# A change to a kernel

A Trainium2 kernel in raw Bass. Each change is traced through the code before it is run; then its result is given, and at the end why.

## The inputs

From the reference program:

~~~python
kernel_name = 'mk_gnn_preln_d1_gnn_r16_673c24'
~~~

The reference program's inputs, by name, type and shape:

~~~text
x: float32 [1024, 512]
src: int32 [16384]
dst: int32 [16384]
L0_gnn_cond: float32 [16, 256, 512]
L0_gnn_bn_w: float32 [512]
L0_gnn_bn_b: float32 [512]
L0_gnn_gcn_in_w: float32 [512, 512]
L0_gnn_gcn_in_b: float32 [512]
L0_gnn_gcn_out_w: float32 [512, 512]
L0_gnn_gcn_out_b: float32 [512]
L0_gnn_Wq: float32 [4, 512, 512]
L0_gnn_Wk: float32 [4, 512, 512]
L0_gnn_Wv: float32 [4, 512, 512]
L0_gnn_Wo: float32 [4, 512, 512]
L0_gnn_ln2_w: float32 [4, 512]
L0_gnn_ln2_b: float32 [4, 512]
L0_gnn_ln3_w: float32 [4, 512]
L0_gnn_ln3_b: float32 [4, 512]
L0_gnn_geglu_w: float32 [4, 512, 4096]
L0_gnn_geglu_b: float32 [4, 4096]
L0_gnn_ffo_w: float32 [4, 2048, 512]
L0_gnn_ffo_b: float32 [4, 512]
~~~

## The kernel

This version passes the check below. Parts that the changes do not touch are left out, as marked.

~~~python
import concourse.bass as bass
from concourse import mybir
from contextlib import ExitStack
def gnn_preln_kernel(
    nc: bass.Bass,
    x: bass.AP,
    src: bass.AP,
    dst: bass.AP,
    condT: bass.AP,
    pieces: bass.AP,
    cols: bass.AP,
    rows: bass.AP,
    out: bass.AP,
):
# ... lines 15 to 22 left out
    P = 128
    N, D = x.shape
    NT, KC = N // P, D // P
# ... lines 26 to 28 left out
    E = src.shape[0] * src.shape[1]
    CHUNKS = E // P
# ... lines 31 to 43 left out
    FIRST_ORDER = (0, 1, 2, 3, 8, 9, 4, 5, 6, 7)
    COL = {"bn_w": 0, "bn_b": 4, "ln2_w": 8, "ln2_b": 24, "ln3_w": 40, "ln3_b": 56, "geglu_b": 72}
    EPS = 1e-5
    FLUSHES = 3
    FLUSH = (CHUNKS + NT - 1) // FLUSHES
    SLOTS = CHUNKS + NT
    RING = 8
    HEAVY, PICKS = 1024.0, 32
    G_FIRST, G_STEP = 15, 14
# ... lines 53 to 61 stand in the diff
    with ExitStack() as ctx:
        def sb(name, shape, dt, where=ctx):
            return where.enter_context(nc.sbuf_tensor(name, shape, dt))
        def sem(name):
            return ctx.enter_context(nc.semaphore(name))
        stage = sb("stage", [P, 2, 1024], f32)
        o_full = sb("o_full", [P, PAIRS, P], f32)
        full = sb("full", [P, 2, D], f32)
        bias_row = sb("bias_row", [P, D], f32)
        cols_sb = sb("cols_sb", [P, cols.shape[1]], f32)
# ... lines 72 to 77 stand in the diff
        rstd = sb("rstd", [P, 1], f32)
        nmx = sb("nmx", [P, 2], f32)
        rsum = sb("rsum", [P, 2], f32)
        rinv = sb("rinv", [P, 2], f32)
        deg = sb("deg", [P, NT], f32)
        dinv = sb("dinv", [P, NT], f32)
        bn = sb("bn", [P, 8], f32)
        x_stats = sb("x_stats", [P, NT, 6], f32)
        x_mv = sb("x_mv", [P, NT, 2], f32)
        x_veps = sb("x_veps", [P, NT], f32)
        x_rstd = sb("x_rstd", [P, NT], f32)
        index = sb("index", [P, 1], f32)
        need = sb("need", [P, 1], f32)
        rows_sum = sb("rows_sum", [P, NT], f32)
        heavy = sb("heavy", [P, NT], f16)
        seat = sb("seat", [P, NT], f32)
        seats = sb("seats", [P, PICKS], f32)
        steps = sb("steps", [P, 32], f32)
        stairs = sb("stairs", [P, 33], f32)
        x_nm = sb("x_nm", [P, NT], f32)
        first_c = sb("first_c", [P, 1], f32)
        start_c = sb("start_c", [P, NT], f32)
        def overlay(*uses):
            made = []
            for use in uses:
                with ExitStack() as where:
                    made.append([sb(*one, where) for one in use])
            big = max(sum(size(one) for one in use) for use in uses)
            ctx.enter_context(nc.sbuf_tensor(f"room_of_{uses[0][0][0]}", [P, big], mybir.dt.int8))
            return made
# ... lines 108 to 112 left out
        (oT_hi, oT_lo), (z2_b, z2_c), (sums_s,) = overlay(
# ... lines 114 to 116 left out
        (h,), (oh_s, oh_d, iota0, iota1, shift, minus, before, ones16, ind, ge, per_col, need_row), (_, raw0) = overlay(
            [("h", [P, NT, D], f32)],
            [("oh_s", [P, RING, P], f16), ("oh_d", [P, RING, HALF], f16), ("iota0", [P, SLOTS + 1], f16),
# ... lines 120 to 122 left out
            [("over_h", [P, 2, 1024], f32), ("raw0", [P, 2, 1024], f32)])
        (w_hi,), (_, dig_h, xs_a) = overlay(
            [("w_hi", [P, 4, KC, D], f32r)],
            [("over_wq_hi", [P, KC, D], f32), ("dig_h", [P, NT, HALF], f32), ("xs_a", [P, NT // 2, D], f32)])
# ... lines 127 to 134 stand in the diff
        (at_lo,), (counts,), (z1, x1), (v_hi, v_lo), (wg_hi, wg_lo), (hs_lo, pick1, lo_c1, xs_c1) = overlay(
            [("at_lo", [P, NT, N], f32r)],
            [("counts", [P, NT, N], f32)],
            [("z1", [P, NT, D], f32), ("x1", [P, NT, D], f32)],
# ... lines 139 to 142 left out
        (x0T,), (oh_s2, oh_d2), (at16,), (kT_hi, kT_lo, pT, xT2_hi), (wf_hi, wf_lo) = overlay(
            [("x0T", [P, KC, N], f32)],
            [("oh_s2", [P, RING, P], f16), ("oh_d2", [P, RING, HALF], f16)],
# ... lines 146 to 149 left out
        (d_low, d_high), (xs_hi,), (pe_, pn, z2, xT2_lo), (f0_hi, f0_lo) = overlay(
            [("d_low", [P, CHUNKS, 32], f16), ("d_high", [P, 32, CHUNKS], f16)],
# ... lines 152 to 155 left out
        (xs_lo,), (z3,), (f1_hi, f1_lo) = overlay(
# ... lines 157 to 159 left out
        (ends_i, low_i, pay, d5, chunk, lane, srt, bank_i), (pick0, lo_c0, xs_c0, later, ones_u), (
            qbd_hi, qbd_lo), (gel, ff) = overlay(
            [("ends_i", [P, 2, CHUNKS], i32), ("low_i", [P, CHUNKS], i32), ("pay", [P, 2, CHUNKS], f32),
             ("d5", [P, 2, CHUNKS], f16), ("chunk", [P, CHUNKS], f32),
             ("lane", [P, CHUNKS], f32), ("srt", [P, 4, SLOTS], f32), ("bank_i", [P, SLOTS], i32)],
# ... lines 165 to 177 left out
        d5_i = dig_l[:, 1, 0:2 * CHUNKS].bitcast(i32).rearrange("p (a n) -> p a n", a=2)
        blk_i = dig_l[:, 2, 0:CHUNKS].bitcast(i32)
        def halves(ap):
            return ap.rearrange("p (n two) -> p n two", two=2)
        def y_place(k):
            return x1[:, 2 * k:2 * k + 2, :].rearrange("p a n -> p (a n)")
        pay_word, lane_of = pay[:, 0, :], pay[:, 1, :]
# ... lines 185 to 192 stand in the diff
        def stairs_by_scalar(c):
            return sum(not stair_by_vector(n) for n in range(c + 1))
        def ring_of(j):
            return (oh_s, oh_d) if j % (2 * RING) < RING else (oh_s2, oh_d2)
# ... lines 197 to 216 left out
        pos, chunk_up = ps[:, 7, 0:CHUNKS], ps[:, 7, CHUNKS:2 * CHUNKS]
# ... lines 218 to 230 left out
        ends_ok, ind_ok, d5_ok, pay_ok = sem("ends_ok"), sem("ind_ok"), sem("d5_ok"), sem("pay_ok")
        col_mm, col_ok, upto_ok, n_mm, need_ok = (sem("col_mm"), sem("col_ok"), sem("upto_ok"), sem("n_mm"),
                                                  sem("need_ok"))
        strip_ok, a_acc = sem("strip_ok"), sem("a_acc")
# ... lines 235 to 241 stand in the diff
        rs, first_rs = sem("rs"), sem("first_rs")
        x_ln, x_rs, x1_ok, x_end_ok = sem("x_ln"), sem("x_rs"), sem("x1_ok"), sem("x_end_ok")
        x0_ok, x0_far, res_ok, x0_mm, x0T_ok = sem("x0_ok"), sem("x0_far"), sem("res_ok"), sem("x0_mm"), sem("x0T_ok")
        bn_ok, bnf_ok, y_far, y_hi, y_lo = sem("bn_ok"), sem("y_far"), sem("bnf_ok"), sem("y_hi"), sem("y_lo")
        c_hi, c_lo, c_near = sem("c_hi"), sem("c_lo"), sem("c_near")
        oh_ok, sign_ok, oh_used, a_hi, a_lo = sem("oh_ok"), sem("sign_ok"), sem("oh_used"), sem("a_hi"), sem("a_lo")
        a_digit, a_low, a_dec = sem("a_digit"), sem("a_low"), sem("a_dec")
        agg_half = sem("agg_half")
        deg_mm, deg_ok, dinv_ok = sem("deg_mm"), sem("deg_ok"), sem("dinv_ok")
        g_mm, xs_ok, xs_hi_ok, xs_lo_ok, agg_mm, gcn_ok = (
            sem("g_mm"), sem("xs_ok"), sem("xs_hi_ok"), sem("xs_lo_ok"), sem("agg_mm"), sem("gcn_ok"))
        w_hi_ok, w_ok = sem("w_hi_ok"), sem("w_ok")
# ... lines 254 to 282 left out
        def attn_place(part, which, half):
            return (w_hi, w_lo)[part][:, which, 2 * half:2 * half + 2, :].rearrange("p k n -> p (k n)")
# ... lines 285 to 332 left out
        def _(sp):
# ... lines 334 to 340 left out
            def piece(n, slot, first=False):
                if not first:
                    sp.wait_ge(w_ok, n - 1)
                sp.dma_start(stage[:, slot, :], pieces[FIRST_ORDER[n]]).then_inc(stage_in[slot], 16)
# ... lines 345 to 347 left out
                piece(n, n % 2)
            for n in range(4, 6):
                piece(n, n % 2)
# ... lines 351 to 356 stand in the diff
            sp.wait_ge(picked, 3)
            sp.dma_start(pick_s, bits(pick0[:, :, :].rearrange("p t n -> p (t n)"))).then_inc(low_out, 16)
            sp.dma_start(low_s, bits(lo_c0[0:PICKS, :])).then_inc(low_out, 16)
            sp.wait_ge(w_ok, FIRST_PIECES)
# ... lines 361 to 366 left out
            def counts_back(n):
                s = TAIL_ORDER[2 * n]
                sp.dma_start(bits(at_hi[:, s:s + 2, :].rearrange("p t n -> p (t n)")), at_s[:, s * N:(s + 2) * N])\
                    .then_inc(at_in[n], 16)
            def layer(l, last=False):
                wait_apart(sp, w_ok, FIRST_PIECES + PIECES * l)
# ... lines 373 to 377 left out
                def load_piece(r, at):
                    sp.wait_ge(w_ok, FIRST_PIECES + PIECES * l + r - 1)
# ... lines 380 to 384 left out
                def load_set(q, c):
                    r = set_piece(q, c)
                    place = stage[:, r % 2, :].rearrange("p (b k n) -> p b k n", b=4, k=2)
                    sp.wait_ge(w_ok, FIRST_PIECES + PIECES * l + r - 1)
                    for v in range(2):
                        part = pieces[bass.ds(FIRST_PIECES + PIECES * l + 4 * q - 1, 2)]                            .rearrange("r p (k v n) -> p r k v n", k=2, v=2)[:, :, :, v, c * P:(c + 1) * P]
                        for row in range(2):
                            sp.dma_start(place[:, (1 + row, 3 * row)[v]], part[:, row]).then_inc(set_in[c], 16)
# ... lines 393 to 403 left out
                sp.wait_ge(w_ok, FIRST_PIECES + PIECES * l + DOWN_PIECE[MG - 1] + 1)
# ... lines 405 to 422 left out
            sp.wait_ge(w_ok, FIRST_PIECES + PIECES * L)
            for half, buf in enumerate((xs_a, xs_b)):
# ... lines 425 to 435 left out
        def _(pool):
# ... lines 437 to 444 left out
            pool.iota(iota0[:, :], pattern=[[1, SLOTS + 1]], base=0, channel_multiplier=0,
# ... lines 446 to 451 left out
                      allow_small_or_imprecise_dtypes=True).then_inc(steps_ok, 1)
            pool.memset(shift[:, :], SHIFT).then_inc(const_ok, 1)
            pool.memset(minus[:, :], MINUS).then_inc(const_ok, 1)
# ... lines 455 to 460 stand in the diff
            def w_low(n, slot, hi, lo):
                pool.wait_ge(w_hi_ok, n + 1)
                pool.tensor_tensor(lo, stage[:, slot, :], bits(hi), ALU.subtract).then_inc(w_ok, 1)
            pool.wait_ge(d5_ok, 1)
            pool.wait_ge(iota_ok, 1)
            pool.tensor_tensor(d_low[:, :, :], d5[:, 0, :].unsqueeze(2).broadcast_to([P, CHUNKS, 32]),
                               iota0[:, 0:32].unsqueeze(1).broadcast_to([P, CHUNKS, 32]),
                               ALU.subtract).then_inc(d_low_ok, 1)
            for half in range(2):
                part = slice(half * NT // 2, (half + 1) * NT // 2)
                pool.wait_ge(x_ln, NT * half + NT)
                pool.tensor_scalar(x_veps[:, part], x_mv[:, part, 1], EPS, None, ALU.add).then_inc(x_rs, 1)
# ... lines 473 to 475 left out
                pool.tensor_tensor(x_nm[:, part], x_mv[:, part, 0], x_rstd[:, part], ALU.mult).then_inc(x_rs, 1)
                pool.wait_ge(x_rs, 4 * half + 3)
                pool.tensor_scalar(x_nm[:, part], x_nm[:, part], -1.0, None, ALU.mult).then_inc(x_rs, 1)
                if half == 0:
                    w_low(0, 0, attn_place(0, 0, 0), attn_place(1, 0, 0))
            pool.wait_ge(b_ln, 2 * KC)
            pool.tensor_scalar(x_veps[:, 0:KC], x_mv[:, 0:KC, 1], EPS, None, ALU.add).then_inc(b_rs, 1)
# ... lines 483 to 486 left out
            def zero_q():
                pool.memset(bits(qbd_hi[:, :, :, :]), 0.0).then_inc(qb_zero, 1)
                pool.memset(bits(qbd_lo[:, :, :, :]), 0.0).then_inc(qb_zero, 1)
# ... lines 490 to 495 stand in the diff
                               bits(cond_hi[0][:, 2:4, :].rearrange("p k n -> p (k n)")), ALU.subtract)\
                .then_inc(c_lo, 1)
            first_rsqrt(0)
# ... lines 499 to 501 left out
            for l in range(L):
# ... lines 503 to 535 left out
                def down_low(q):
                    r = DOWN_PIECE[q]
                    w_low(FIRST_PIECES + PIECES * l + r, r % 2, down_place(0, q), down_place(1, q))
                def ahead_low(m):
                    r = AHEAD_PIECE[m]
                    w_low(FIRST_PIECES + PIECES * l + r, r % 2, attn_place(0, m // 2, m % 2), attn_place(1, m // 2, m % 2))
                def set_low(q, c):
# ... lines 543 to 551 left out
                    if full_set:
                        pool.tensor_tensor(lo[:, A21, :], stage[:, r % 2, 0:256], bits(hi[:, A21, :]),
                                           ALU.subtract).then_inc(w_ok, 1)
                    else:
                        pool.tensor_tensor(lo[:, 3:7, :], sums_s[:, :, :], bits(hi[:, 3:7, :]),
                                           ALU.subtract).then_inc(w_ok, 1)
# ... lines 558 to 594 left out
        def _(act):
            def w_high(n, slot, place):
                wait_apart(act, stage_in[slot], 8 * n + (16 if slot == 0 else 8))
                act.activation(place, stage[:, slot, :], ACT.Copy).then_inc(w_hi_ok, 1)
# ... lines 599 to 606 left out
            for b in range(NT):
                last = act.activation(upto[:, b, :], before[:, :], ACT.Identity, scale=deg[:, b:b + 1])
            last.then_inc(upto_ok, 1)
            act.wait_ge(n_mm, 1)
            act.activation(need[0:NT, :], ps[0:NT, 1, 0:1], ACT.Copy, scale=1.0 / P, bias=(P - 1) / 2 / P)\
                .then_inc(need_ok, 1)
            act.wait_ge(need_ok, 1)
            act.activation(need[0:NT, :], need[0:NT, :], ACT.Copy, bias=ROUND).then_inc(need_ok, 1)
            act.wait_ge(need_ok, 2)
            act.activation(need_row[0:NT, :], need[0:NT, 0:1].broadcast_to([NT, P]), ACT.Copy, bias=-ROUND)\
                .then_inc(need_ok, 1)
            def d_apart(first, end):
                for v in range(first, end):
                    last = act.activation(d_high[:, v, :], d5[:, 1, :], ACT.Sign, scale=2.0, bias=steps[:, v:v + 1])
# ... lines 621 to 624 left out
            def z1_of(t):
                act.wait_ge(x_rs, 4)
                act.activation(z1[:, t, :], x1[:, t, :], ACT.Identity, scale=x_rstd[:, t:t + 1],
                               bias=x_nm[:, t:t + 1]).then_inc(x0_ok, 1)
            def x0T_of(t):
                act.wait_ge(x0_mm, t + 1)
                act.activation(x0T[:, :, t * P:(t + 1) * P],
                               ps[:, 4 + t % 4, :].rearrange("p (k n) -> p k n", n=P), ACT.Relu)\
                    .then_inc(x0T_ok, 1)
            def y_high(k):
                act.wait_ge(bn_ok, 3)
                act.activation(yT_hi[:, k, :], x0T[:, k, :], ACT.Identity, scale=bn[:, k:k + 1],
                               bias=bn[:, KC + k:KC + k + 1]).then_inc(y_hi, 1)
            def y_by_scalar(k):
                act.activation(y_place(k), x0T[:, k, :], ACT.Identity, scale=bn[:, k:k + 1],
                               bias=bn[:, KC + k:KC + k + 1]).then_inc(y_far, 1)
# ... lines 641 to 643 left out
            def xs_of_g(t):
                act.wait_ge(g_mm, t + 1)
                act.activation(xs_of(t), ps[:, 4 + t % 4, :], ACT.Identity, scale=dinv[:, t:t + 1])\
                    .then_inc(xs_ok, 1)
                xs_high(t)
            def sign(c):
                if c >= RING:
                    act.wait_ge(oh_used, c - RING + 1)
                act.activation(oh_d[:, c % RING, 0:SLOTS + 1], iota0[:, :], ACT.Sign, scale=-1.0,
                               bias=chunk[:, c:c + 1])\
                    .then_inc(sign_ok, 1)
            def signs(first, end):
                for c in range(first, end):
                    if not stair_by_vector(c):
                        sign(c)
            for n in range(2):
                w_high(n, n, attn_place(0, 0, n))
# ... lines 661 to 675 left out
            for t in range(NT):
                first = G_FIRST + 1 + G_STEP * t
                signs(first, min(first + G_STEP, CHUNKS))
# ... lines 679 to 681 left out
            def a_digits(f):
                def cut_at(t):
                    if f == 2:
                        act.wait_ge(a_acc, t + 1)
                    act.activation(high_of(f, t), ps[:, t, :], ACT.Copy, scale=1 / DIGIT).then_inc(a_digit, 1)
                def high(t):
                    act.wait_ge(a_dec, t + 1)
                    act.activation(at_hi[:, t, :], at16[:, t, :], ACT.Copy, bias=FLUSHES * MID_LOW,
                                   accum_out=rows_sum[:, t:t + 1]).then_inc(a_hi, 1)
                act.wait_ge(oh_used, CHUNKS + FLUSH * (f + 1))
# ... lines 692 to 695 left out
                if f == 2:
                    for t in range(2, NT):
                        high(t)
                    for half in range(2):
                        r = slice(half * NT // 2, (half + 1) * NT // 2)
# ... lines 701 to 731 stand in the diff
            act.wait_ge(agg_half, 1)
            act.wait_ge(raw_in, 16)
            act.wait_ge(at_out, 32)
            for part in range(2):
                cond_high(0, 0, part, raw0)
            act.wait_ge(agg_mm, NT)
            for l in range(L):
# ... lines 739 to 753 left out
                def q_copy(use, p):
                    bank = (X_BANK, Y_BANK)[p % 2] if use else FIRST_BANK[p]
                    act.wait_ge(q_mm, 2 * FIRST * l + FIRST * use + p + 1)
                    act.activation(z3[:, FIRST:2 * FIRST, p * P:(p + 1) * P],
                                   ps[:, bank, :].rearrange("d (t n) -> d t n", n=P), ACT.Copy, scale=Q_SCALE)\
# ... lines 759 to 777 left out
                def x3_high(t):
                    wait_apart(act, t3_mm, NT * l + t + 1)
                    for k in range(KC):
                        last = act.activation(z3[:, t, k * P:(k + 1) * P],
                                              ps[:, T3_BANK[t], k * P:(k + 1) * P], ACT.Identity,
                                              scale=cols_sb[:, bass.ds(COL["ln3_w"] + KC * l + k, 1)],
                                              bias=cols_sb[:, bass.ds(COL["ln3_b"] + KC * l + k, 1)])
# ... lines 785 to 789 left out
                def piece_high(r, place):
                    wait_apart(act, stage_in[r % 2], 16 * (FIRST_PIECES // 2 + LOADS * l + loads(r)))
                    act.activation(place, stage[:, r % 2, :], ACT.Copy).then_inc(w_hi_ok, 1)
                def up_high(r):
                    piece_high(r, up_place(0, 0, r))
                def unit(u, g, p, par, t, last=False, first=False, opens_last=False):
# ... lines 796 to 799 left out
                    for b in range(2):
                        e = act.activation(pe_[:, b, :], ps[:, S_BANK, b * M:(b + 1) * M], ACT.Exp,
                                           bias=nmx[:, b:b + 1], accum_out=rsum[:, b:b + 1])
# ... lines 803 to 874 left out
                def gelu(s):
                    wait_apart(act, u_mm, 6 * l + s + 1)
                    act.activation(gel[:, s % 2, :], ps[:, step_bank(0, 0, s, 1), :], ACT.Gelu,
                                   bias=gate_bias(0, s % 2)).then_inc(gel_ok, 1)
# ... lines 879 to 921 left out
                def set_gelu(q, c, e):
                    n = short_set(l, q, c)
                    wait_apart(act, sum_ok, 5 * n + (3, 5)[e])
                    act.activation(gel[:, e, :], gel[:, e, :], ACT.Gelu, bias=gate_bias(q, c)).then_inc(gel_ok, 1)
                def full_gelu(e):
                    x, y, z, v = set_banks(1, 0)
                    wait_apart(act, u_mm, 6 * l + 5 + e)
                    act.activation(gel[:, e, :], ps[:, (v, y)[e], :], ACT.Gelu, bias=gate_bias(1, 0)).then_inc(gel_ok, 1)
# ... lines 930 to 987 left out
            for t in TAIL_ORDER:
                act.wait_ge(h_ffo, 64 * L - NT + t + 1)
                act.activation(xs_hi[:, t, :], h[:, t, :], ACT.Identity, scale=dinv[:, t:t + 1]).then_inc(xs_hi_ok, 1)
# ... lines 991 to 1000 left out
        def _(dve):
            dve.sem_inc(o_part_ok, 2)
            dve.sem_inc(h_att, 1)
            def norm_stats(k, parts):
# ... lines 1005 to 1011 left out
                dve.tensor_scalar(veps[:, :], mv[:, 1:2], EPS, None, ALU.add).then_inc(ln, 1)
# ... lines 1013 to 1031 left out
            dve.tensor_scalar(pay_half[:, :, 1], ends_i[:, 1, :], 1.0, -0.5, ALU.add, ALU.mult).then_inc(pay_ok, 1)
            dve.tensor_scalar(pay_half[:, :, 0], low_i[:, :], -0.5, None, ALU.mult).then_inc(pay_ok, 1)
# ... lines 1034 to 1056 left out
            dve.tensor_reduce(pos, pos_in.rearrange("p b c -> p c b"), AX.X, ALU.add).then_inc(pos_ok, 1)
            dve.wait_ge(pos_ok, 2)
            dve.tensor_scalar(chunk_up, pos, 1.0 / P, ROUND, ALU.mult, ALU.add).then_inc(pos_ok, 1)
            dve.wait_ge(pos_ok, 3)
            dve.tensor_scalar(chunk[:, :], chunk_up, ROUND, 0.5, ALU.subtract, ALU.add).then_inc(pos_ok, 1)
            dve.wait_ge(pos_ok, 4)
            dve.scalar_tensor_tensor(lane[:, :], chunk[:, :], -float(P), pos, ALU.mult, ALU.add).then_inc(pos_ok, 1)
# ... lines 1064 to 1082 left out
            def batch_scale():
# ... lines 1084 to 1086 left out
                dve.tensor_tensor(sc, x_veps[:, KC:2 * KC], cols_sb[:, COL["bn_w"]:COL["bn_w"] + KC], ALU.mult)\
                    .then_inc(bn_ok, 1)
                dve.wait_ge(bn_ok, 1)
                dve.tensor_tensor(sh, x_mv[:, 0:KC, 0], sc, ALU.mult).then_inc(bn_ok, 1)
                dve.wait_ge(bn_ok, 2)
                dve.tensor_tensor(sh, cols_sb[:, COL["bn_b"]:COL["bn_b"] + KC], sh, ALU.subtract).then_inc(bn_ok, 1)
            def scatter(c):
                if c >= RING:
                    dve.wait_ge(oh_used, c - RING + 1)
                if stair_by_vector(c):
                    dve.tensor_scalar(oh_d[:, c % RING, 0:SLOTS + 1], iota0[:, :], chunk[:, c:c + 1], 2.0,
                                      ALU.is_lt, ALU.mult)
                dve.tensor_scalar(oh_d[:, c % RING, 2 * P:4 * P].bitcast(f32), lane_of, lane[:, c:c + 1],
                                  pay_word[:, c:c + 1], ALU.is_equal, ALU.mult).then_inc(oh_ok, 1)
            def cond_low(n, slot, part, raw):
                wait_apart(dve, c_hi, 2 * n + part + 1)
                place = slice(2 * part, 2 * part + 2)
                dve.tensor_tensor(cond_lo[slot][:, place, :].rearrange("p k n -> p (k n)"), raw[:, part, :],
                                  bits(cond_hi[slot][:, place, :].rearrange("p k n -> p (k n)")), ALU.subtract)\
                    .then_inc(c_lo, 1)
            def xs_low(t):
                dve.wait_ge(xs_hi_ok, t + 1)
                dve.tensor_tensor(xs_lo[:, t, :], xs_of(t), bits(xs_hi[:, t, :]), ALU.subtract).then_inc(xs_lo_ok, 1)
            def first_w_low(n):
                dve.wait_ge(w_hi_ok, n + 1)
                which = max(FIRST_ORDER[n] - 2, 0) // 2
                dve.tensor_tensor(attn_place(1, which, n % 2), stage[:, n % 2, :], bits(attn_place(0, which, n % 2)),
                                  ALU.subtract).then_inc(w_ok, 1)
# ... lines 1115 to 1117 left out
            def y_of(k):
                dve.wait_ge(bn_ok, 3)
                dve.tensor_scalar(y_place(k), x0T[:, k, :], bn[:, k:k + 1], bn[:, KC + k:KC + k + 1], ALU.mult, ALU.add)\
# ... lines 1121 to 1128 left out
            def scatters(first, end):
                for c in range(first, end):
# ... lines 1131 to 1146 left out
            dve.wait_ge(w_ok, 1)
            first_w_low(1)
            for k in range(2, KC):
                y_low(k)
            for c in range(G_FIRST + 1, CHUNKS):
                scatter(c)
                if c == G_FIRST + 6:
                    dve.wait_ge(deg_mm, 1)
                    dve.tensor_scalar(stairs[0:32, 0:32], ps[0:32, 2, 0:32], 0.5, None, ALU.mult).then_inc(stairs_ok, 1)
                    dve.tensor_scalar(stairs[0:32, 32:33], ps[0:32, 2, 0:1], -0.5, None, ALU.mult).then_inc(stairs_ok, 1)
                    dve.wait_ge(stairs_ok, 2)
                    for q in range(4):
                        last = dve.scalar_tensor_tensor(deg[32 * q:32 * q + 32, :], stairs[0:32, q:32:4], 1.0,
                                                        stairs[0:32, q + 1:33:4], ALU.add, ALU.subtract)
                    last.then_inc(deg_ok, 1)
                if c == 40:
                    strips()
                    dve.tensor_scalar(ge[0:NT, :], iota0[0:NT, 0:SLOTS], first_c[0:NT, 0:1], None, ALU.is_ge)\
                        .then_inc(ge_ok, 1)
                if c == 64:
                    dve.wait_ge(ge_mm, 1)
                    dve.tensor_scalar(bank_i[0:1, :], ps[0:1, 3, 0:SLOTS], float(HALF), -float(HALF),
                                      ALU.mult, ALU.add).then_inc(bank_ok, 1)
                if c in range(G_FIRST + G_STEP + 4, CHUNKS, G_STEP):
                    xs_low((c - G_FIRST - G_STEP - 4) // G_STEP)
            to, of, w, upper = (srt[:, n, :] for n in range(4))
            to_1 = pay[:, :, :].rearrange("p a c -> p (a c)")[:, 0:SLOTS]
            dve.wait_ge(oh_used, CHUNKS)
            dve.tensor_copy(to, ps[:, 0, 0:SLOTS]).then_inc(srt_ok, 1)
            dve.tensor_copy(of, ps[:, 1, 0:SLOTS]).then_inc(srt_ok, 1)
            dve.wait_ge(srt_ok, 2)
            dve.tensor_tensor(to_1, ps[:, 0, 1:SLOTS + 1], to, ALU.subtract).then_inc(srt_ok, 1)
            dve.tensor_tensor(of, ps[:, 1, 1:SLOTS + 1], of, ALU.subtract).then_inc(srt_ok, 1)
# ... lines 1180 to 1190 stand in the diff
                if j >= 2 * RING:
                    dve.wait_ge(oh_used, n - 2 * RING + 1)
                if not coded_by_scalar(j):
                    dve.tensor_scalar(s_place[:, slot, :], iota0[:, 0:P], of[:, j:j + 1], w[:, j:j + 1],
                                      ALU.is_equal, ALU.mult)
                dve.tensor_scalar(d_place[:, slot, :], iota1[:, :], to[:, j:j + 1], None, ALU.is_equal)\
                    .then_inc(oh_ok, 1)
            def take_low(f, t):
                dve.wait_ge(a_digit, NT * f + t + 1)
                dve.scalar_tensor_tensor(low_of(f, t), high_of(f, t), -DIGIT, ps[:, t, :],
                                         ALU.mult, ALU.add).then_inc(a_low, 1)
            def add_middle(t):
                dve.wait_ge(a_low, NT + t + 1)
                dve.tensor_tensor(both_of(0, t), both_of(0, t), both_of(1, t), ALU.add).then_inc(a_acc, 1)
            def at_low(t):
                dve.wait_ge(a_hi, t + 1)
                dve.scalar_tensor_tensor(at_lo[:, t, :], at16[:, t, :], FLUSHES * MID_LOW,
                                         bits(at_hi[:, t, :]), ALU.add, ALU.subtract).then_inc(a_lo, 1)
            def add_last(t):
                dve.wait_ge(a_acc, t + 1)
                dve.wait_ge(a_low, NT * FLUSHES - NT + t + 1)
                dve.tensor_tensor(at16[:, t, :], both_of(2, t), both_of(0, t), ALU.add).then_inc(a_dec, 1)
            for j in range(FLUSH * FLUSHES):
# ... lines 1214 to 1222 stand in the diff
                        for t in range(NT):
                            add_middle(t)
            def pick_rows():
                dve.wait_ge(seat_ok, 1)
                dve.wait_ge(iota_ok, 4)
                dve.tensor_tensor(pick[0][:, :, :], seats[:, :].unsqueeze(1).broadcast_to([P, NT, PICKS]),
                                  seat[:, :].unsqueeze(2).broadcast_to([P, NT, PICKS]), ALU.is_equal)\
                    .then_inc(pick_ok, 1)
            def take_picked(use, n):
                dve.wait_ge(pick_mm, 3 * use + n + 1)
# ... lines 1233 to 1239 stand in the diff
                take_low(last, t)
            add_last(1)
            for t in range(4, 6):
                take_low(last, t)
# ... lines 1244 to 1254 left out
            dve.wait_ge(heavy_ok, 1)
            dve.scalar_tensor_tensor(seat[:, :], ps[:, NT - 1, 0:NT], 1.0, heavy[:, :], ALU.add, ALU.mult)\
                .then_inc(seat_ok, 1)
            pick_rows()
# ... lines 1259 to 1265 stand in the diff
                if use:
                    dve.wait_ge(g_mm, NT + t + 1)
                    dve.wait_ge(x1_ok, NT + t + 1)
                    dve.scalar_tensor_tensor(h[:, t, :], ps[:, t, :], dinv[:, t:t + 1], z_end(t),
                                             ALU.mult, ALU.add).then_inc(res_ok, 1)
                else:
                    dve.wait_ge(agg_mm, t + 1)
                    dve.scalar_tensor_tensor(h[:, t, :], ps[:, t, :], dinv[:, t:t + 1], bias_row[:, :],
                                             ALU.mult, ALU.add).then_inc(gcn_ok, 1)
            def hs_low(t):
                dve.wait_ge(xs_hi_ok, NT + TAIL_ORDER.index(t) + 1)
                dve.scalar_tensor_tensor(hs_lo[:, t, :], h[:, t, :], dinv[:, t:t + 1], bits(xs_hi[:, t, :]),
                                         ALU.mult, ALU.subtract).then_inc(xs_lo_ok, 1)
# ... lines 1279 to 1281 left out
            def gcn_end():
                for t in TAIL_ORDER:
                    hs_low(t)
                for t in range(NT):
                    dve.wait_ge(x_end_ok, t + 1)
                    dve.scalar_tensor_tensor(z_end(t), z_end(t), 0.0, x_end(t), ALU.max, ALU.add).then_inc(x1_ok, 1)
                take_picked(1, 0)
                dve.wait_ge(row_in, 16 * (L + 2))
                for t in range(NT):
                    dve.wait_ge(x1_ok, t + 1)
                    dve.tensor_tensor(z_end(t), z_end(t), bias_row[:, :], ALU.add).then_inc(x1_ok, 1)
                dve.wait_ge(w_ok, FIRST_PIECES + PIECES * L)
# ... lines 1294 to 1297 left out
            def z2_of(g, k, place=z2):
                norm_wait(k)
                dve.tensor_scalar(place[:, :], h[:, g, :], mv[:, 0:1], rstd[:, 0:1],
                                  ALU.subtract, ALU.mult).then_inc(z2_ok, 1)
# ... lines 1302 to 1306 left out
            def first_aggregates(use):
# ... lines 1308 to 1311 left out
                dve.tensor_scalar(first_veps, first_mv[:, :, 1], EPS, None, ALU.add).then_inc(first_ln, 1)
            def first_z2(use, tiles):
                if tiles[0] == 0:
                    dve.wait_ge(first_rs, use + 1)
                for t in tiles:
                    dve.tensor_scalar(z2_first[t], h[:, t, :], first_mv[:, t, 0:1], first_rstd[:, t:t + 1],
                                      ALU.subtract, ALU.mult).then_inc(z2_ok, 1)
# ... lines 1319 to 1339 left out
            for l in range(L):
# ... lines 1341 to 1349 left out
                def first_x2_full(k):
                    wait_apart(dve, t2_mm, 2 * FIRST * l + k + 1)
                    dve.tensor_scalar(z3[:, k, :], ps[:, FIRST_BANK[k], :],
                                      cols_sb[:, bass.ds(COL["ln2_w"] + KC * l + k, 1)],
                                      cols_sb[:, bass.ds(COL["ln2_b"] + KC * l + k, 1)],
                                      ALU.mult, ALU.add).then_inc(full2_ok, 1)
# ... lines 1356 to 1442 left out
                def residual(g, k):
                    dve.wait_ge(wo_mm, GROUPS * l + g + 1)
                    dve.tensor_tensor(h[:, g, :], h[:, g, :], ps[:, Y_BANK, :], ALU.add).then_inc(h_att, 1)
                    wait_apart(dve, h_att, GROUPS * l + g + 2)
                    norm_stats(k, [h[:, g, :]])
                def z3_of(g, k):
                    norm_wait(k)
                    dve.tensor_scalar(z3[:, g, :], h[:, g, :], mv[:, 0:1], rstd[:, 0:1],
                                      ALU.subtract, ALU.mult).then_inc(z3_ok, 1)
                    if not (isinstance(g, int) and g >= NT - 2):
                        add_bias(g)
                def add_bias(g):
                    dve.wait_ge(z3_ok, GROUPS * l + g + 1)
                    dve.tensor_tensor(h[:, g, :], h[:, g, :], bias_row[:, :], ALU.add).then_inc(h_bias, 1)
                def up_low(r):
                    n = FIRST_PIECES + PIECES * l + r
                    wait_apart(dve, w_hi_ok, n + 1)
                    dve.tensor_tensor(up_place(1, 0, r), stage[:, r, :], bits(up_place(0, 0, r)), ALU.subtract)\
                        .then_inc(w_ok, 1)
# ... lines 1462 to 1505 left out
                def mlp_step(s):
# ... lines 1507 to 1509 left out
                    dve.scalar_tensor_tensor(ff[:, s % 2, :], ps[:, step_bank(0, 0, s, 0), :], value_bias(0, s % 2),
                                             gel[:, s % 2, :], ALU.add, ALU.mult).then_inc(ff_ok, 1)
                def t_sums(part, which):
                    for n in which:
                        a, b, after = {1: (12, 11, 0), 3: (22, 12, 0), 2: (22, 11, 1), 4: (21, 22, 3)}[n]
                        wait_apart(dve, x3_ok, 2 + NT * l + (NT - 1, NT)[part])
                        if after:
                            dve.wait_ge(t_ok, 8 * l + 4 * part + after)
# ... lines 1518 to 1527 left out
                def weight_sums(q, c):
# ... lines 1529 to 1533 left out
                    dve.wait_ge(w_ok, FIRST_PIECES + PIECES * l + before_it + 1)
                    dve.tensor_tensor(s1, a21, a22, ALU.add).then_inc(s_ok, 1)
# ... lines 1536 to 1540 left out
                def set_first(q, c):
# ... lines 1542 to 1545 left out
                    dve.tensor_tensor(pre, ps[:, y, :], pre, ALU.add).then_inc(sum_ok, 1)
                    dve.wait_ge(block_mm, 7 * n + 3)
                    dve.wait_ge(sum_ok, 5 * n + 1)
                    dve.tensor_tensor(pre_5, ps[:, z, :], pre, ALU.add).then_inc(sum_ok, 1)
                    dve.wait_ge(block_mm, 7 * n + 4)
                    dve.wait_ge(sum_ok, 5 * n + 2)
                    dve.tensor_tensor(gel[:, 0, :], ps[:, v, :], pre_5, ALU.add).then_inc(sum_ok, 1)
                def set_last(q, c):
# ... lines 1554 to 1561 left out
                    dve.tensor_tensor(ff[:, 0, :], ps[:, z, :], gel[:, 0, :], ALU.mult).then_inc(ff_ok, 1)
                    dve.wait_ge(block_mm, 7 * n + 7)
                    dve.tensor_tensor(gel[:, 1, :], ps[:, v, :], pre, ALU.add).then_inc(sum_ok, 1)
                    dve.wait_ge(f_ok, e + 2)
                    dve.wait_ge(gel_ok, e + 2)
                    dve.scalar_tensor_tensor(ff[:, 1, :], ps[:, x, :], value_bias(q, c), gel[:, 1, :],
                                             ALU.add, ALU.mult).then_inc(ff_ok, 1)
                def full_set(e):
# ... lines 1570 to 1573 left out
                    dve.scalar_tensor_tensor(ff[:, e, :], ps[:, (z, x)[e], :], value_bias(1, 0), gel[:, e, :],
                                             ALU.add, ALU.mult).then_inc(ff_ok, 1)
# ... lines 1576 to 1629 left out
                if l < L - 1:
                    r = AHEAD_PIECE[MG - 1]
                    wait_apart(dve, w_hi_ok, FIRST_PIECES + PIECES * l + r + 1)
                    dve.tensor_tensor(attn_place(1, 3, 1), stage[:, r % 2, :], bits(attn_place(0, 3, 1)),
                                      ALU.subtract).then_inc(w_ok, 1)
# ... lines 1635 to 1637 left out
        def _(pe):
            def product(bank, steps, first=True, last=True):
                n = len(steps)
                for i, (l_hi, l_lo, r_hi, r_lo) in enumerate(steps):
                    pe.matmul(bank, l_hi, r_hi, start=(first and i == 0), stop=False)
                    pe.matmul(bank, l_hi, r_lo, start=False, stop=False)
                    end = pe.matmul(bank, l_lo, r_hi, start=False, stop=(last and i == n - 1))
                return end
# ... lines 1646 to 1674 left out
            def g_product(t, bank, ks=range(KC)):
# ... lines 1676 to 1678 left out
                if ks.stop == KC:
                    last.then_inc(g_mm, 1)
# ... lines 1681 to 1684 left out
            for c in range(CHUNKS):
                pe.wait_ge(sign_ok, stairs_by_scalar(c))
                pe.wait_ge(oh_ok, c + 1)
                codes = halves(oh_d[:, c % RING, 2 * P:4 * P])
                for a in range(2):
                    last = pe.matmul(ps[:, a, 0:SLOTS + 1], codes[:, :, 1 - a], oh_d[:, c % RING, 0:SLOTS + 1],
                                     start=(c == 0), stop=(c == CHUNKS - 1))
                last.then_inc(oh_used, 1)
# ... lines 1693 to 1695 left out
                if c == G_FIRST:
                    pe.wait_ge(d_oh_ok, 1)
                    pe.wait_ge(d_apart_ok, 2)
                    for e in range(CHUNKS):
                        last = pe.matmul(ps[0:32, 2, 0:32], d_low[:, e, :], d_high[:, :, e], start=(e == 0),
                                         stop=(e == CHUNKS - 1))
# ... lines 1702 to 1706 left out
                if c in range(G_FIRST, G_FIRST + G_STEP * NT, G_STEP):
                    t = (c - G_FIRST) // G_STEP
                    if t == 0:
                        pe.wait_ge(y_lo, KC)
                        pe.wait_ge(w_ok, 2)
# ... lines 1712 to 1717 left out
            def open_sums(f):
                for t in range(NT):
                    if f:
                        pe.wait_ge(a_low, NT * f - NT + t + 1)
                    pe.matmul(ps[:, t, :], minus[:, :], shift[:, :], start=True, stop=(f > 0))
# ... lines 1723 to 1729 stand in the diff
            pe.wait_ge(bank_ok, 1)
            pe.wait_ge(const_ok, 6)
            for j in range(FLUSH * FLUSHES):
                if j % FLUSH == 0:
                    open_sums(j // FLUSH)
                if j % RING == 0:
                    _, at = nc.values_load_multi_w_load_instructions(
                        bank_i[0:1, j:j + RING], engines=[mybir.EngineType.PE], min_val=0, max_val=N // P * HALF - HALF,
                        skip_runtime_bounds_check_because="a count of blocks, 1 to 8, times 512 less 512")
# ... lines 1739 to 1745 stand in the diff
            def aggregate():
                spare = NT - 1
                early = 5
                def one(s, t):
                    r = slice(t * P, (t + 1) * P)
                    pe.matmul(ps[:, t, :], at_hi[:, s, r], xs_hi[:, s, :], start=(s == 0 and t != spare), stop=False)
                    return pe.matmul(ps[:, t, :], at_hi[:, s, r], xs_lo[:, s, :], start=False,
                                     stop=(s == NT - 1 and t >= early))
                def half(t, which):
                    for s in range(which * NT // 2, (which + 1) * NT // 2):
# ... lines 1756 to 1760 left out
                def has(s):
                    pe.wait_ge(a_hi, s + 1)
                    pe.wait_ge(xs_lo_ok, s + 1)
                def free(t):
                    pe.wait_ge(a_low, NT * FLUSHES - NT + t + 1)
# ... lines 1766 to 1813 left out
            for l in range(L):
# ... lines 1815 to 1819 left out
                def v_product(u, mc, slot, bank=V_BANK):
                    if u is not None:
# ... lines 1822 to 1887 left out
                def wo_product(g):
                    pe.wait_ge(o_ok, g + 1)
                    if g == GROUPS * l:
                        pe.wait_ge(w_ok, PIECES * l + FIRST_PIECES)
# ... lines 1892 to 1928 left out
                def full_product():
                    x, y, z, v = set_banks(1, 0)
                    pe.wait_ge(w_ok, FIRST_PIECES + PIECES * l + set_piece(1, 0) + 1)
# ... lines 1932 to 1939 left out
                def set_product(q, c):
# ... lines 1941 to 1945 left out
                    pe.wait_ge(w_ok, FIRST_PIECES + PIECES * l + set_piece(q, c) + 1)
# ... lines 1947 to 1968 left out
                def unit(u, g, p, par, t, last=False, first=False, opens_last=False):
# ... lines 1970 to 1975 left out
                    if p == 3 and last:
                        pe.wait_ge(w_ok, FIRST_PIECES + PIECES * l + 2)
# ... lines 1978 to 2017 left out
                pe.wait_ge(w_ok, PIECES * l + FIRST_PIECES - (2 if l else 0))
# ... lines 2019 to 2037 left out
                def down_product(q):
                    pe.wait_ge(w_ok, FIRST_PIECES + PIECES * l + DOWN_PIECE[q] + 1)
# ... lines 2040 to 2080 left out
            def scaled(s, part):
                pe.wait_ge((xs_hi_ok, xs_lo_ok)[part], NT + TAIL_ORDER.index(s) + 1)
# ... lines 2083 to 2122 left out
            pe.wait_ge(w_ok, FIRST_PIECES + PIECES * L)
# ... lines 2124 to 2126 left out
def _arrays(inputs):
# ... lines 2128 to 2130 left out
    P, L = 128, a["Wq"].shape[0]
# ... lines 2132 to 2142 left out
    cond = a["cond"].reshape(8, 512, 4, P).transpose(0, 3, 2, 1)
# ... lines 2144 to 2163 left out
~~~

## The check

Each version is built for the chip and then run in the instruction-level simulator with its race detector on. The run must end, and the outputs must be finite and agree with the reference within bounds. A version can fail by a data race, a semaphore race, a deadlock, NaN or inf, wrong values, a read of memory that it has not written, or a refusal by the build. The simulator fills memory that was never written with NaN and refuses most reads of bytes that still belong to an earlier tile.

## Change 1, to the kernel above

~~~diff
--- before.py
+++ after.py
@@ -53,9 +53,11 @@
     DIGIT, MID_LOW, MID_HIGH = 5776.0, 2880.0, 2880.0
     SHIFT, MINUS = 545.0, -238.5
     ROUND = 1.5 * 2.0 ** 23
+    FAR = 2.0 ** 14
+    DECODE_AT = 11
     Q_SCALE = 0.125
     assert NT == GROUPS and L * 32 == 128 and FLUSH * FLUSHES == CHUNKS + NT - 1 and CHUNKS == P
-    assert MID_LOW == MID_HIGH
+    assert MID_LOW == MID_HIGH and FAR > 2 * DIGIT and FAR * (2 * P) < 2.0 ** 24
     assert (E + N) * (1 + 2.0 ** -8) < HEAVY * (PICKS - 1)
     assert P * SHIFT * MINUS == -(MID_LOW + DIGIT * MID_HIGH) and FLUSH * P + 1 <= 2 * MID_LOW + 1
     assert (FLUSH * P + 1) * DIGIT - DIGIT * MID_HIGH - MID_LOW < 2.0 ** 24 and MID_LOW + DIGIT * MID_HIGH < 2.0 ** 24
@@ -72,6 +74,7 @@
         ident = sb("ident", [P, P], f32)
         mhalf = sb("mhalf", [P, NT], f32)
         exp_table = sb("exp_table", [P, 1], f32)
+        digit_c = sb("digit_c", [P, 1], f32)
         stats = sb("stats", [P, 2, 6], f32)
         mv = sb("mv", [P, 2], f32)
         veps = sb("veps", [P, 1], f32)
@@ -127,8 +130,9 @@
         (w_lo,), (_, dig_l, xs_b) = overlay(
             [("w_lo", [P, 4, KC, D], f32r)],
             [("over_wq_lo", [P, KC, D], f32), ("dig_l", [P, NT, HALF], f32), ("xs_b", [P, NT // 2, D], f32)])
-        (at_hi,), cond, xT3 = overlay(
+        (at_hi,), (far,), cond, xT3 = overlay(
             [("at_hi", [P, NT, N], f32r)],
+            [("far", [P, 2, RING - 2, P], f32)],
             [(f"cond{s}_{part}", [P, KC, 2 * M], f32r) for s in range(2) for part in ("hi", "lo")],
             [(f"xT3{s}_{part}", [P, KC, HALF], f32r) for s in range(2) for part in ("hi", "lo")])
         cond_hi, cond_lo, xT3_hi, xT3_lo = cond[0::2], cond[1::2], xT3[0::2], xT3[1::2]
@@ -185,8 +189,16 @@
         pay_half = halves(pay_word.bitcast(f16))
         minus_of = ends_i[:, :, :].rearrange("p a c -> p (a c)")[:, 0:SLOTS].bitcast(f32)
         def coded_by_scalar(j):
-            return j % 3 > 0
-        def codes_by_scalar(j):
+            return 0 < j % RING < RING - 1
+        def batch_of(j):
+            return [n for n in range(FLUSH * FLUSHES) if coded_by_scalar(n)
+                    and (n // RING, n // FLUSH) == (j // RING, j // FLUSH)]
+        def batches(f):
+            made = [batch_of(j) for j in range(FLUSH * f, FLUSH * (f + 1)) if coded_by_scalar(j)]
+            return [b for n, b in enumerate(made) if n == 0 or b != made[n - 1]]
+        def batch_number(j):
+            return sum(b[0] <= j for f in range(FLUSHES) for b in batches(f)) - 1
+        def apart_by_scalar(j):
             return sum(coded_by_scalar(n) for n in range(j + 1))
         def stair_by_vector(c):
             return c > G_FIRST and (c - G_FIRST) % (G_STEP // 2) == 0
@@ -235,7 +247,7 @@
         start_mm, start_ok, rank_mm, pos_ok = sem("start_mm"), sem("start_ok"), sem("rank_mm"), sem("pos_ok")
         heavy_ok, order_mm, seat_ok, pick_ok, pick_mm, picked = (
             sem("heavy_ok"), sem("order_mm"), sem("seat_ok"), sem("pick_ok"), sem("pick_mm"), sem("picked"))
-        code_ok, square_ok = sem("code_ok"), sem("square_ok")
+        code_ok, far_ok, apart_ok = sem("code_ok"), sem("far_ok"), sem("apart_ok")
         ge_ok, ge_mm, bank_ok, srt_ok = sem("ge_ok"), sem("ge_mm"), sem("bank_ok"), sem("srt_ok")
         d_apart_ok, steps_ok, stairs_ok, d_low_ok, d_oh_ok, b_ln, b_rs = sem("d_apart_ok"), sem("steps_ok"), sem("stairs_ok"), sem("d_low_ok"), sem("d_oh_ok"), sem("b_ln"), sem("b_rs")
         ln, first_ln = sem("ln"), sem("first_ln")
@@ -351,6 +363,7 @@
             sp.wait_ge(oh_used, CHUNKS + FLUSH * FLUSHES)
             sp.dma_start(raw0[:, :, :].rearrange("p a n -> p (a n)"), condT[0].rearrange("p k n -> p (k n)"))\
               .then_inc(raw_in, 16)
+            sp.wait_ge(w_ok, 6)
             piece(6, 0)
             for n in range(7, FIRST_PIECES):
                 piece(n, n % 2)
@@ -455,6 +468,7 @@
             pool.iota(seats[:, :], pattern=[[1, PICKS]], base=1, channel_multiplier=0,
                       allow_small_or_imprecise_dtypes=True).then_inc(iota_ok, 1)
             pool.memset(ones_u[:, :], 1.0).then_inc(const_ok, 1)
+            pool.memset(digit_c[:, :], DIGIT).then_inc(far_ok, 1)
             def rsqrt(k):
                 pool.wait_ge(ln, 3 * k + 3)
                 pool.tensor_tensor(rstd[:, :], veps[:, :], mhalf[:, 0:1], ALU.pow).then_inc(rs, 1)
@@ -490,6 +504,13 @@
             def first_rsqrt(use):
                 pool.wait_ge(first_ln, (2 * FIRST + 1) * (use + 1))
                 pool.tensor_tensor(first_rstd, first_veps, mhalf[:, 0:FIRST], ALU.pow).then_inc(first_rs, 1)
+            for f in range(FLUSHES - 1):
+                pool.wait_ge(g_mm, NT)
+                pool.wait_ge(xs_lo_ok, NT)
+                pool.wait_ge(a_low, NT * f + 1)
+                for n in range(2 * f + 2, 2 * f + 4):
+                    which = max(FIRST_ORDER[n] - 2, 0) // 2
+                    w_low(n, n % 2, attn_place(0, which, n % 2), attn_place(1, which, n % 2))
             w_low(9, 1, attn_place(0, 2, 1), attn_place(1, 2, 1))
             pool.wait_ge(c_hi, 2)
             pool.tensor_tensor(cond_lo[0][:, 2:4, :].rearrange("p k n -> p (k n)"), raw0[:, 1, :],
@@ -701,31 +722,36 @@
                         act.wait_ge(a_hi, r.stop)
                         act.dma_start(at_s[:, r.start * N:r.stop * N], bits(at_hi[:, r, :].rearrange("p t n -> p (t n)")))\
                             .then_inc(at_out, 16)
-            def code_square(j):
-                if j >= 2 * RING:
-                    act.wait_ge(oh_used, CHUNKS + j - 2 * RING + 1)
-                act.activation(ring_of(j)[0][:, j % RING, :], iota0[:, 0:P], ACT.Square, bias=minus_of[:, j:j + 1])\
-                    .then_inc(square_ok, 1)
-            def code_weigh(j):
-                place = ring_of(j)[0][:, j % RING, :]
-                act.wait_ge(square_ok, codes_by_scalar(j))
-                act.activation(place, place, ACT.Relu, scale=-DIGIT, bias=srt[:, 2, j:j + 1])\
+            def code_apart(j):
+                batch, n = batch_of(j), batch_number(j)
+                if n >= 2 and j == batch[0]:
+                    act.wait_ge(code_ok, n - 1)
+                act.activation(far[:, n % 2, j - batch[0], :], iota0[:, 0:P], ACT.Abs, scale=FAR,
+                               bias=minus_of[:, j:j + 1]).then_inc(apart_ok, 1)
+            def code_weigh(batch):
+                first, end, n = batch[0], batch[-1] + 1, batch_number(batch[0])
+                if end > 2 * RING:
+                    act.wait_ge(oh_used, CHUNKS + end - 2 * RING)
+                act.wait_ge(apart_ok, apart_by_scalar(end - 1))
+                act.activation(ring_of(first)[0][:, first % RING:first % RING + end - first, :],
+                               far[:, n % 2, 0:end - first, :], ACT.Relu, scale=-1.0, bias=digit_c[:, 0:1])\
                     .then_inc(code_ok, 1)
-            act.wait_ge(srt_ok, 9)
+            act.wait_ge(srt_ok, 10)
+            act.wait_ge(far_ok, 1)
+            code_apart(batches(0)[0][0])
             for f in range(FLUSHES):
-                coded = [j for j in range(FLUSH * f, FLUSH * (f + 1)) if coded_by_scalar(j)]
-                code_square(coded[0])
-                for j, ahead in zip(coded, coded[1:]):
-                    code_square(ahead)
-                    code_weigh(j)
-                    if f == 1 and j == coded[len(coded) // 2]:
-                        for n in range(2, 4):
-                            w_high(n, n % 2, attn_place(0, 0, n % 2))
-                code_weigh(coded[-1])
-                if f == FLUSHES - 1:
-                    act.wait_ge(xs_lo_ok, NT)
-                    for n in range(4, 6):
-                        w_high(n, n % 2, attn_place(0, (FIRST_ORDER[n] - 2) // 2, n % 2))
+                after = [b[0] for b in batches(f)[1:]] + ([batches(f + 1)[0][0]] if f < FLUSHES - 1 else [None])
+                for batch, ahead in zip(batches(f), after):
+                    for j in batch[1:]:
+                        code_apart(j)
+                    if ahead is not None:
+                        code_apart(ahead)
+                    code_weigh(batch)
+                if f < FLUSHES - 1:
+                    if f:
+                        act.wait_ge(xs_lo_ok, NT)
+                    for n in range(2 * f + 2, 2 * f + 4):
+                        w_high(n, n % 2, attn_place(0, max(FIRST_ORDER[n] - 2, 0) // 2, n % 2))
                 a_digits(f)
             for n in range(6, FIRST_PIECES):
                 w_high(n, n % 2, attn_place(0, (FIRST_ORDER[n] - 2) // 2, n % 2))
@@ -1180,11 +1206,12 @@
             dve.wait_ge(srt_ok, 4)
             dve.tensor_scalar(upper, to_1, HALF + 1.0, None, ALU.is_ge).then_inc(srt_ok, 1)
             dve.tensor_scalar(w, to_1, 1.0, None, ALU.is_ge).then_inc(srt_ok, 1)
+            dve.tensor_scalar(minus_of, of, -FAR, DIGIT, ALU.mult, ALU.add).then_inc(srt_ok, 1)
             dve.wait_ge(srt_ok, 6)
             dve.scalar_tensor_tensor(to, upper, -float(HALF), to_1, ALU.mult, ALU.add).then_inc(srt_ok, 1)
             dve.scalar_tensor_tensor(w, upper, DIGIT - 1.0, w, ALU.mult, ALU.add).then_inc(srt_ok, 1)
-            dve.wait_ge(srt_ok, 8)
-            dve.tensor_scalar(minus_of, of, -1.0, None, ALU.mult).then_inc(srt_ok, 1)
+            dve.wait_ge(srt_ok, 9)
+            dve.tensor_tensor(minus_of, minus_of, w, ALU.subtract).then_inc(srt_ok, 1)
             def one_hots(j):
                 n, slot = CHUNKS + j, j % RING
                 s_place, d_place = ring_of(j)
@@ -1214,9 +1241,7 @@
                 one_hots(j)
                 if j == 1:
                     xs_low(NT - 1)
-                if j in (80, 83):
-                    first_w_low(2 + (j - 80) // 3)
-                if j >= FLUSH and j % FLUSH == 2 * RING - 1:
+                if j >= FLUSH and j % FLUSH == DECODE_AT:
                     for t in range(NT):
                         take_low(j // FLUSH - 1, t)
                     if j // FLUSH == 2:
@@ -1233,7 +1258,6 @@
                 out = lo_c[use][0:PICKS, (n - 1) * HALF:n * HALF] if n else xs_c[use][0:PICKS, :]
                 dve.tensor_copy(out, ps[0:PICKS, NT - 1, :]).then_inc(picked, 1)
             last = FLUSHES - 1
-            first_w_low(4)
             take_low(last, 0)
             add_last(0)
             for t in range(1, 4):
@@ -1259,7 +1283,8 @@
             for t in range(3, NT):
                 at_low(t)
             for n in range(3):
-                first_w_low(5 + n)
+                if n:
+                    first_w_low(5 + n)
                 take_picked(0, n)
             first_w_low(8)
             def gcn_out(use, t):
@@ -1723,7 +1748,7 @@
                     if f == 0:
                         at = 3 * P - t % 4 * P
                         pe.matmul(ps[:, t, :], one_of[t // 4], strip[:, at:at + HALF], start=False, stop=True)
-            pe.wait_ge(srt_ok, 8)
+            pe.wait_ge(srt_ok, 9)
             pe.wait_ge(strip_ok, 3)
             pe.wait_ge(xs_ok, NT)
             pe.wait_ge(deg_ok, 1)
@@ -1739,7 +1764,7 @@
                 n, slot = CHUNKS + j, j % RING
                 s_place, d_place = ring_of(j)
                 if coded_by_scalar(j):
-                    pe.wait_ge(code_ok, codes_by_scalar(j))
+                    pe.wait_ge(code_ok, batch_number(j) + 1)
                 pe.wait_ge(oh_ok, n + 1)
                 pe.matmul(sums[:, bass.ds(at[j % RING], HALF)], s_place[:, slot, :], d_place[:, slot, :],
                           start=False, stop=False, skip_group_check=True).then_inc(oh_used, 1)
~~~

### Trace

**Step 1, the hunks in order.**
- Constants: adds `FAR` = 16384 and `DECODE_AT` = 11, and extends an assert.
- `digit_c` [P,1] f32 is new.
- `far` [P,2,6,128] f32 joins the room of `at_hi`.
- `coded_by_scalar` becomes `0 < j % 8 < 7`; `batch_of`, `batches`, `batch_number` and `apart_by_scalar` are new.
- `far_ok` and `apart_ok` replace `square_ok`.
- SP waits for `w_ok` 6 before piece 6.
- Pool sets `digit_c` (`far_ok`) and takes over the low parts of pieces 2 to 5.
- Scalar: Abs per slot into `far`, one Relu per batch into `oh_s`/`oh_s2`; pieces 2 to 5 are cut earlier.
- Vector: `minus_of` is built in two operations, making `srt_ok` 10 in all; decoding moves to 11; `first_w_low` 2 to 5 are dropped.
- PE waits for `srt_ok` 9 and for `code_ok` per batch.

**Step 2, the numbers.** CHUNKS = 128 and NT = 8, so SLOTS = 136 and FLUSH = 135 // 3 = 45. The slots are j = 0..134. Batches of flush 0: 1..6, 9..14, 17..22, 25..30, 33..38, 41..44, which is six. Flush 1: 45..46, 49..54, 57..62, 65..70, 73..78, 81..86, 89, which is seven. Flush 2: 90..94, 97..102, 105..110, 113..118, 121..126, 129..134, which is six. There are 19 in all. The longest has 6 slots, the size `RING - 2` of `far`, and none crosses a ring, so `first % RING` up to the end is one contiguous range. `far[:, n % 2, 0:k, :]` and the output agree in shape, with k = 1 for slot 89.

**Step 3, is the new code value right?** The bias is `DIGIT - FAR*of - w`. At i = of, Abs gives 5776 - w, and Relu(-that + 5776) gives w, for w = 0, 1 or 5776. Elsewhere the distance is at least 16384 - 5776 = 10608, so Relu gives 0. The terms are integers below 2^24 for |of| < 256, hence exact in fp32. 5776 = 4 * 1444 is exact in f16. The Trainium skill's ScalarE page puts relu and abs in every table set as filler and evaluates the affine as one fused operation, so neither a set switch nor an approximation enters. The bias is a [P,1] f32 operand, which is legal.

**Step 4, `srt_ok`.** Vector increments: `to`, `of` 1, 2; differences 3, 4; `upper` 5; `w` 6; `minus_of` 7; `to` 8; `w` 9; `minus_of` 10. Does waiting for 6 still cover `upper` and `w`? The third operation comes after both in Vector's strict FIFO, so 6 means both are done. `minus_of` first reads `of`, covered by `wait_ge(srt_ok, 4)`. The subtraction reads increments 7 and 9 behind `wait_ge(srt_ok, 9)`. Scalar waits for 10. PE and the one-hots need 9. Nothing reads a half-made value.

**Step 5, `far` hazards on Scalar.** Start: `code_apart(1)`, then 2..6, then ahead 9 into buffer 1, then the weigh waits `apart_ok` 6. Batch 1: 10..14, then ahead 17, where n = 2 waits `code_ok` 1, the first weigh, already issued. Middle: batch 5 (41..44) has ahead 45, number 6, waiting for `code_ok` 5, which batch 4 gave. Last: batch 18, first slot 129, waits 17, given by batch 16. Neither reuse nor read-after-write lacks a wait, and no wait looks forward. `digit_c` is covered by `act.wait_ge(far_ok, 1)`.

**Step 6, does `far` clash with `at_hi`?** `far` is 6 KiB of a 32 KiB room. `high(t)` overwrites it after `a_dec`, which follows `a_low` and `a_digit` of flush 2, behind `oh_used` = 128 + 135. PE reached that only after `code_ok` 19, the last read of `far`. The printed `cond` use comes after `at_out` 32. The room is therefore free in both directions.

**Step 7, ring reuse.** A weigh with end > 16 waits `oh_used` >= 128 + end - 16: for batch 17..22, end = 23 waits 135, so slots 0..6 are consumed, the last one matching 22 - 16. For 129..134, 128 + 119 covers slot 118. Vector writes only slots 0 and 7 of the code ring, disjoint bytes. PE waits `batch_number(j) + 1`, e.g. 7 for j = 45 and 13 for j = 89.
The first pass into `oh_s2` lies over `x0T`. Scalar's start is behind Vector's `srt_ok`, which comes after Vector's batch-norm reads, and after the g products of `xs_of_g`.

**Step 8, can decoding at 11 block?** At j = 56 Vector needs `oh_used` 128 + 41; PE can give 45 in flush 0. It then waits `a_digit`, which Scalar gives after batch 5 and `w_high(2)`, `w_high(3)`. Those need pieces 2 and 3, behind `w_ok` 1 and 2, both old. At j = 101 the need is 86 of 90. Scalar's last weigh of flush 1 needs 74. PE opens flush 1 on `a_low` from j = 56. No cycle here.

**Step 9, the piece chain.** Pool waits `g_mm` 8, `xs_lo_ok` 8 (tile 7 at j = 1) and `a_low` 1, then makes 2 and 3: `w_ok` 3, 4. SP's pieces 4 and 5 need exactly those. Scalar's `w_high(4)`, `w_high(5)` precede `a_digits(1)`; Pool's 4 and 5 wait `a_low` 9, after it. `w_ok` reaches 6, and SP loads piece 6. Pieces 4 and 5 were queued before SP's `oh_used` wait, so SP is not standing in the way.

**Step 10, destinations.** Pieces 2, 3 go to which = 0 (orders 2, 3), bytes 0..8K, the filler below `dig_h` and `dig_l`. They replace weights read by the g products; Scalar saw `g_mm` 8 through `xs_of_g`, and Pool waits for it itself. Pieces 4, 5 go to which = (8-2)//2 = 3, bytes 24K..32K, over `xs_a`/`xs_b`. `act.wait_ge(xs_lo_ok, NT)` at f = 1 and Pool's own wait close both. `dig_h` and `dig_l` at 8K..24K are untouched.

**Step 11, two engines raise `w_ok`.** Could Vector's `first_w_low(6)` pass Pool's 5? It needs `w_hi_ok` 7, which needs piece 6, which SP holds with `sp.wait_ge(w_ok, 6)`. At the low end Pool's 2 is behind `g_mm`, which is behind PE's `w_ok` 2. So each count has one meaning. Without that SP line piece 6 could have gone at 5; the line is present. Vector skips n = 0, so piece 5 is not counted twice: 6, 7, 8 by Vector and 9 by Pool give ten.

**Step 12, `minus_of` lifetime.** It lies in `ends_i`, later `pick0`. `pick_rows` follows the last decode, after all Abs reads through `code_ok` and `oh_used`. Its earlier write comes long after `pay_ok` readers of `ends_i`. `digit_c` adds 4 bytes of data a partition, and there is one more semaphore; the totals cannot be formed from the printed lines.

**Step 13, weighing.** No printed line leaves a fault. The riskiest new access is Pool's and Scalar's write over `xs_a`/`xs_b` and the shared `w_ok` count, closed by the `xs_lo_ok` waits and `sp.wait_ge(w_ok, 6)`. What remains is left-out waits on `srt_ok` or `w_ok`. The forecast is a pass.

Verdict before the run: it passes the check (chance of passing: 84 in 100).

### Result

The version passed the check. It also gave the right result on a Trainium2 chip.

## Why change 1 passed

A near version failed with a semaphore race:

~~~text
SemaphoreRace: DVE (I-6474) increments semaphore 197:w_ok from 6 to 7 and is not ordered after SP (I-73)'s wait for it >= 6, which can be met by Pool (I-829) (incremented it to 6) and also by this update: on hardware the wait may pass after either.
~~~

From that version to this one:

~~~diff
--- before.py
+++ after.py
@@ -364,4 +364,5 @@
             sp.dma_start(raw0[:, :, :].rearrange("p a n -> p (a n)"), condT[0].rearrange("p k n -> p (k n)"))\
               .then_inc(raw_in, 16)
+            sp.wait_ge(w_ok, 6)
             piece(6, 0)
             for n in range(7, FIRST_PIECES):
~~~

The riskiest point is `w_ok`, one counter that Pool and Vector both raise. Change 1 gives Pool the low parts of pieces 2 to 5 and leaves Vector pieces 1, 6, 7 and 8.

`piece(6, 0)` by itself waits only for `w_ok` 5, and `piece(7, 1)` waits for 6. Without the added line, piece 6 can be loaded before Pool has finished piece 5. Scalar can then cut piece 6, and Vector's `first_w_low(6)` waits only for `w_hi_ok` 7. Nothing orders it after Pool's subtraction for piece 5, so either engine could give the sixth increment. The near version's message says this: SP's wait for >= 6 can be met by Pool's I-829 and also by Vector's I-6474. The message names the instructions only by id. That they are the low parts of pieces 5 and 6 follows from the code.

With `sp.wait_ge(w_ok, 6)` before `piece(6, 0)`, the load, the cut and Vector's increment all follow Pool's sixth. The rule is that each counted wait must be met by one set of increments. It comes from the check and the message. In the kernel before the change, Vector alone made the increments for pieces 1 to 8 in queue order, so pieces 5 and 6 could not swap.

The trace in hindsight. The forecast was right. Step 11 decided it: it asks whether Vector's `first_w_low(6)` can pass Pool's piece 5, closes that with SP's wait, and says that without the line "piece 6 could have gone at 5", which is the near version's fault. One sentence of step 11 goes too far: "each count has one meaning" holds only up to 8. SP's piece 9 waits for `w_ok` 8, which Vector's piece 7 gives, and no printed line orders Vector's piece 8 against Pool's piece 9, so either can make the ninth increment. This is harmless in the printed code, because SP waits for 10 with `wait_apart(sp, w_ok, FIRST_PIECES + PIECES * l)` before it loads a layer's pieces, and it was so before the change. The pass settles, for the simulator's check, the doubts left over unprinted waits on `srt_ok` and `w_ok` and over the space total that step 12 could not form. The separate chip run gave the right result.

To carry over. When part of a sequence counted on one semaphore moves to another engine, check for each wait on that count that every increment which it does not count is ordered after the wait or after the increments which it counts, and that a wait for the lower count does not let the next piece start early.
